# Rebalancing PSUM evacuation between ScalarE and VectorE, with a reordered TensorE slot and fewer filler matmuls, in a software-pipelined window-attention kernel

A Trainium2 kernel in raw Bass, reviewed for correctness before it was run.

## The reference

~~~python
import numpy as np
import jax
import jax.numpy as jnp
def _softmax(x, axis=-1):
    return jax.nn.softmax(x, axis=axis)
def _gelu(x):
    return jax.nn.gelu(x, approximate=True)
def _silu(x):
    return jax.nn.silu(x)
def _sigmoid(x):
    return jax.nn.sigmoid(x)
def _layernorm(x, axis=-1, eps=1e-05):
    m = jnp.mean(x, axis=axis, keepdims=True)
    v = jnp.var(x, axis=axis, keepdims=True)
    return (x - m) / jnp.sqrt(v + eps)
def _scatter_add(tgt, idx, src, axis=0):
    return tgt.at[idx].add(src)
def _segment_sum(src, seg, n):
    return jax.ops.segment_sum(src, seg, n)
kernel_name = 'mk_conv_preact_d1_conv_nhwc384_r2_fe2ccc'
def setup_inputs(seed: int=0):
    np.random.seed(seed)
    _w = jnp.asarray
    def _rec_inputs():
        import jax
        import jax.numpy as jnp
        _gk = jax.random.key(seed)
        x = -0.0001204 + 0.9999 * jax.random.normal(jax.random.fold_in(_gk, 1), (8, 56, 88, 192), jnp.float32)
        return x
    x = _rec_inputs()
    def _L0_conv_setup():
        import jax, jax.numpy as jnp
        import numpy as np
        WH, WW = (7, 11)
        NUM_HEADS = 8
        key = jax.random.key(seed)
        ks = jax.random.split(key, 5)
        B, H, W, C = (8, 56, 88, 192)
        x = jax.random.normal(ks[0], (B, H, W, C), dtype=jnp.float32)
        s = 1.0 / np.sqrt(C)
        qkv_w = jax.random.normal(ks[1], (C, 3 * C), dtype=jnp.float32) * s
        qkv_b = jax.random.normal(ks[2], (3 * C,), dtype=jnp.float32) * 0.02
        proj_w = jax.random.normal(ks[3], (C, C), dtype=jnp.float32) * s
        proj_b = jax.random.normal(ks[4], (C,), dtype=jnp.float32) * 0.02
        return {'x': x, 'qkv_w': qkv_w, 'qkv_b': qkv_b, 'proj_w': proj_w, 'proj_b': proj_b}
    _L0_conv_all = _L0_conv_setup()
    _L0_conv_in = {k: v for k, v in _L0_conv_all.items() if k in ('qkv_w', 'qkv_b', 'proj_w', 'proj_b')}
    del _L0_conv_all
    return {'x': x, 'L0_conv_qkv_w': _L0_conv_in['qkv_w'], 'L0_conv_qkv_b': _L0_conv_in['qkv_b'], 'L0_conv_proj_w': _L0_conv_in['proj_w'], 'L0_conv_proj_b': _L0_conv_in['proj_b']}
def reference(x, L0_conv_qkv_w, L0_conv_qkv_b, L0_conv_proj_w, L0_conv_proj_b):
    import jax
    import jax.numpy as jnp
    def _L0_conv_ref(x, qkv_w, qkv_b, proj_w, proj_b):
        import jax, jax.numpy as jnp
        import numpy as np
        WH, WW = (7, 11)
        NUM_HEADS = 8
        B, H, W, C = x.shape
        Wh, Ww = (WH, WW)
        nh = NUM_HEADS
        hd = C // nh
        pad_h = (Wh - H % Wh) % Wh
        pad_w = (Ww - W % Ww) % Ww
        xp = jnp.pad(x, ((0, 0), (0, pad_h), (0, pad_w), (0, 0)))
        Hp, Wp = (xp.shape[1], xp.shape[2])
        nH, nW = (Hp // Wh, Wp // Ww)
        xw = xp.reshape(B, nH, Wh, nW, Ww, C).transpose(0, 1, 3, 2, 4, 5)
        Bnw = B * nH * nW
        N = Wh * Ww
        xw = xw.reshape(Bnw, N, C)
        qkv = xw @ qkv_w + qkv_b
        q, k, v = jnp.split(qkv, 3, axis=-1)
        q = q.reshape(Bnw, N, nh, hd).transpose(0, 2, 1, 3)
        k = k.reshape(Bnw, N, nh, hd).transpose(0, 2, 1, 3)
        v = v.reshape(Bnw, N, nh, hd).transpose(0, 2, 1, 3)
        attn = jnp.einsum('bhnd,bhmd->bhnm', q, k) / jnp.sqrt(jnp.float32(hd)).astype(q.dtype)
        attn = jax.nn.softmax(attn, axis=-1)
        out = jnp.einsum('bhnm,bhmd->bhnd', attn, v)
        out = out.transpose(0, 2, 1, 3).reshape(Bnw, N, C)
        out = out @ proj_w + proj_b
        out = out.reshape(B, nH, nW, Wh, Ww, C).transpose(0, 1, 3, 2, 4, 5).reshape(B, Hp, Wp, C)
        if pad_h or pad_w:
            out = out[:, :H, :W, :]
        return out
    def _gn(v, G=32, eps=1e-05):
        B_, H_, W_, C_ = v.shape
        g = v.reshape(B_, H_, W_, G, C_ // G)
        m = jnp.mean(g, axis=(1, 2, 4), keepdims=True)
        s = jnp.var(g, axis=(1, 2, 4), keepdims=True)
        return ((g - m) / jnp.sqrt(s + eps)).reshape(v.shape)
    def _ln_c(v, eps=1e-06):
        m = jnp.mean(v, axis=-1, keepdims=True)
        s = jnp.var(v, axis=-1, keepdims=True)
        return (v - m) / jnp.sqrt(s + eps)
    def _ln_t(v, eps=1e-05):
        m = jnp.mean(v, axis=-1, keepdims=True)
        s = jnp.var(v, axis=-1, keepdims=True)
        return (v - m) / jnp.sqrt(s + eps)
    def _to_tokens(v):
        B_, H_, W_, C_ = v.shape
        return v.reshape(B_, H_ * W_, C_)
    def _from_tokens(t, like):
        return t.reshape(like.shape)
    x = x + _L0_conv_ref(_gn(x), L0_conv_qkv_w, L0_conv_qkv_b, L0_conv_proj_w, L0_conv_proj_b)
    return x
_drawn_inputs = setup_inputs
def setup_inputs(seed=0):
    import zlib
    import numpy as np
    out = dict(_drawn_inputs(seed))
    spreads = {}
    factors = {'L0_conv_qkv_b': 2.72, 'L0_conv_proj_b': 2.989}
    for name, (base, spread) in spreads.items():
        noise = np.random.default_rng([zlib.crc32(name.encode()), seed]).standard_normal(out[name].shape)
        drawn = base * np.exp(spread * noise) if base else spread * noise
        out[name] = jnp.asarray(drawn.astype(out[name].dtype))
    for name, factor in factors.items():
        out[name] = (out[name] * factor).astype(out[name].dtype)
    return out
~~~

## The kernel before

This version passed the check below.

~~~python
import math
from contextlib import ExitStack
import concourse.bass as bass
from concourse import mybir
F32 = mybir.dt.float32
F32R = mybir.dt.float32r
F16 = mybir.dt.float16
ALU = mybir.AluOpType
ACT = mybir.ActivationFunctionType
AXIS = mybir.AxisListType
RMAX = bass.bass_isa.ReduceOp.max
BATCH, HEIGHT, WIDTH, CH = 8, 56, 88, 192
WIN_H, WIN_W = 7, 11
TOK = WIN_H * WIN_W
TOKE = TOK + 1
HEADS, HD = 8, 24
GROUPS, GCH = 32, 6
EPS = 1e-5
NWC = WIDTH // WIN_W
STRIPS = 2
ROWS = STRIPS * WIN_H
PART = ROWS * NWC
BLOCKS = BATCH * HEIGHT // ROWS
BLOCKS_IMG = HEIGHT // ROWS
WINS = STRIPS * NWC
PAIRS = WINS // 2
N_PAIRS = BLOCKS * PAIRS
TILES = WIN_W
COLS = WINS * TOK
CA, CB = 128, CH - 128
ROW_G, NG, NJ = 32, 4, 2
AUG = HD + 1
STEP_TILES = [(0, 2), (2, 2), (4, 2), (6, 1), (7, 1), (8, 1), (9, 1), (10, 1)]
BODY = 2
SLOTS = BODY * PAIRS
LAST_IT = BLOCKS // BODY - 1
NORM_LEAD = PAIRS + 3
SPLIT_LEAD = PAIRS + 2
X_LEAD = PAIRS + 1
AV_LAG = 2
O_LAG = AV_LAG + 1
T_LAG = O_LAG + 1
P_LAG = PAIRS + O_LAG
Y_LAG = PAIRS - 1
V_BUFS = 4
FULL = 128
PAD = FULL - TOK
AUG_ONE = 32768.0
WARM = 2
MARGIN = 4.0
LOG_SHIFT = math.log(64.0)
A_HI, B_BOTH, A_LO = range(3)
def window_attention(nc, x, qkv_w, qkv_b, proj_w, proj_b, out):
    x_blk = x.rearrange("b (s r) (w c) d -> (b s) (r w) (c d)", r=ROWS, c=WIN_W)
    out_blk = out.rearrange("b (s r) (w c) d -> (b s) (r w) (c d)", r=ROWS, c=WIN_W)
    with ExitStack() as ctx:
        def sb(name, shape, dt=F32):
            return ctx.enter_context(nc.sbuf_tensor(name, shape, dt))
        def sem(name):
            return ctx.enter_context(nc.semaphore(name))
        ident = sb("ident", [128, 128])
        ident16 = sb("ident16", [128, 128], F16)
        ident_aug = sb("ident_aug", [TOK, TOKE], F32R)
        ones = sb("ones", [128, PART])
        wA, wB = sb("wA", [CA, 3 * CH]), sb("wB", [128, 3 * CH])
        pA, pB = sb("pA", [CA, CH]), sb("pB", [128, CH])
        PARTS = ("hiA", "loA", "hiB", "loB")
        wqk = {k: sb(f"wqk_{k}", [128, 4, NG, ROW_G], F16) for k in PARTS}
        wv = {k: sb(f"wv_{k}", [128, CH], F16) for k in PARTS}
        wp = {k: sb(f"wp_{k}", [128, CH], F16) for k in PARTS}
        b_qk, aug, zeros = sb("b_qk", [128, 4]), sb("aug", [128, 4]), sb("zeros", [128, 4])
        bvA, bvB, b_proj = sb("bvA", [CA, 1]), sb("bvB", [CB, 1]), sb("b_proj", [1, CH])
        bvA_rep, bvB_rep = sb("bvA_rep", [CA, PART]), sb("bvB_rep", [CB, PART])
        bias_out = sb("bias_out", [PART, CH])
        big_parts, big_own, big = sb("big_parts", [128, 4, 3]), sb("big_own", [128, 4]), sb("big", [128, 4])
        big_inv = sb("big_inv", [128, 4])
        exp_scale, out_scale, exp_shift = sb("exp_scale", [128, 1]), sb("out_scale", [128, 1]), sb("exp_shift", [128, 1])
        HALF = 2 * WIN_W
        x_stat = [sb(f"x_stat{h}", [PART, HALF, CH]) for h in range(2)]
        stat6 = sb("stat6", [PART, 2, GROUPS, 6])
        mean_all, var_all = sb("mean_all", [PART, BATCH * GROUPS]), sb("var_all", [PART, BATCH * GROUPS])
        rstd_all, newton = sb("rstd_all", [PART, BATCH * GROUPS]), sb("newton", [PART, BATCH * GROUPS])
        st_dev, st_sq = sb("st_dev", [PART, 2, GROUPS, 2]), sb("st_sq", [PART, 2, GROUPS, 2])
        st_sum = sb("st_sum", [PART, GROUPS])
        x_norm = [sb(f"x_norm{p}", [PART, TILES, CH]) for p in range(2)]
        x_split = [sb(f"x_split{p}", [PART, TILES, 2 * CH], F16) for p in range(2)]
        y_blk = [sb(f"y_blk{p}", [PART, TILES, CH]) for p in range(2)]
        xT = [sb(f"xT{p}", [128, 3, COLS + PAD], F16) for p in range(2)]
        oT = [sb(f"oT{p}", [128, 3, TILES, PART], F16) for p in range(2)]
        def sb_qk(name):
            return sb(name, [128, 4 * TOKE + PAD], F16)
        q_hi, q_lo = sb_qk("q_hi"), sb_qk("q_lo")
        k_hi = [sb_qk(f"k_hi{p}") for p in range(2)]
        k_lo = [sb_qk(f"k_lo{p}") for p in range(2)]
        v_hi = [sb(f"v_hi{p}", [TOK, 2 * HEADS, HD + 1], F16) for p in range(V_BUFS)]
        v_lo = [sb(f"v_lo{p}", [TOK, 2 * HEADS, HD + 1], F16) for p in range(V_BUFS)]
        neg_max = sb("neg_max", [TOK, 4, NG, ROW_G], F32R)
        probs = sb("probs", [TOK, NG * 4 * TOK])
        p_hi = [sb(f"p_hi{p}", [TOK, NG * 4 * TOK + PAD], F16) for p in range(2)]
        p_lo = [sb(f"p_lo{p}", [TOK, NG * 4 * TOK + PAD], F16) for p in range(2)]
        recip = sb("recip", [TOK, 2 * HEADS, 1])
        o_sb = [sb(f"o_sb{p}", [TOK, 2, CH]) for p in range(2)]
        o_split = sb("o_split", [TOK, 2, 2 * CH], F16)
        ps_s = ctx.enter_context(nc.psum_tensor("ps_s", [128, NG, 512], F32))
        ps_q = ctx.enter_context(nc.psum_tensor("ps_q", [128, 512], F32))
        ps_k = ctx.enter_context(nc.psum_tensor("ps_k", [128, 512], F32))
        ps_a = ctx.enter_context(nc.psum_tensor("ps_a", [128, 512], F32))
        ps_b = ctx.enter_context(nc.psum_tensor("ps_b", [128, 512], F32))
        ps_b16 = ps_b[:, :].bitcast(F16)
        pe_scores, pe_scoresT, pe_max = sem("pe_scores"), sem("pe_scoresT"), sem("pe_max_added")
        pe_q, pe_k, pe_v = sem("pe_q"), sem("pe_k"), sem("pe_v")
        pe_av, pe_oT, pe_proj, pe_xT = sem("pe_av"), sem("pe_oT"), sem("pe_proj"), sem("pe_xT")
        act_k, act_v, act_exp = sem("act_k"), sem("act_v"), sem("act_exp")
        act_p, act_o, act_oT, act_x = sem("act_p"), sem("act_o"), sem("act_oT"), sem("act_x")
        dve_max, dve_q_hi, dve_q = sem("dve_max"), sem("dve_q_hi"), sem("dve_q")
        dve_k, dve_v = sem("dve_k"), sem("dve_v")
        dve_norm, dve_recip = sem("dve_norm"), sem("dve_recip")
        dve_xT, dve_out = sem("dve_xT"), sem("dve_out")
        pool_p, pool_o, pool_x, pool_y = sem("pool_p"), sem("pool_o"), sem("pool_x"), sem("pool_y")
        dma_x = [sem(f"dma_x{p}") for p in range(2)]
        dma_y = [sem(f"dma_y{p}") for p in range(2)]
        dma_out = [sem(f"dma_out{p}") for p in range(2)]
        pool_centred, pool_norm, pool_passed = sem("pool_centred"), sem("pool_norm"), sem("pool_passed")
        dma_w, dma_bqk, dma_stat = sem("dma_w"), sem("dma_bqk"), [sem("dma_stat0"), sem("dma_stat1")]
        pool_const, setup_w = sem("pool_const"), sem("setup_w")
        weights_big = sem("weights_big")
        dve_stat, pe_stat, setup_chain = sem("dve_stat"), sem("pe_stat"), sem("setup_chain")
        stats_chain = sem("stats_chain")
        act_sqrt, stats_done, stat_read = sem("act_sqrt"), sem("stats_done"), sem("stat_read")
        pe_bias, setup_done = sem("pe_bias"), sem("setup_done")
        def reach(eng, semaphore, count):
            if isinstance(count, int) and count <= 0:
                return
            eng.wait_ge(semaphore, count)
        def exists(index, limit=N_PAIRS):
            return not isinstance(index, int) or 0 <= index < limit
        def parity(s):
            return (s // PAIRS) % 2
        def slots(eng, slot):
            for s in range(-NORM_LEAD, SLOTS):
                slot(0, s)
            with eng.Fori(1, LAST_IT) as it:
                base = eng.snap(it * SLOTS)
                for s in range(SLOTS):
                    slot(base, s)
            for s in range(SLOTS + P_LAG):
                slot(LAST_IT * SLOTS, s)
        def x_step(bufs, s):
            t0, n = STEP_TILES[s % PAIRS]
            return bufs[parity(s)][:, t0:t0 + n, :]
        def xT_tokens(buf, chunk, c):
            v = xT[buf][:, chunk, 0:COLS].rearrange("p (t w c r) -> p t w c r", t=STRIPS, w=NWC, c=WIN_W)
            return v[:, :, :, c, :]
        def xT_psum(chunk, c):
            at = (3 * c + chunk) * PART
            return ps_b16[:, at:at + PART].rearrange("p (t r w) -> p t w r", t=STRIPS, r=WIN_H)
        def oT_tokens(buf, chunk, pair):
            strip, w = 2 * pair // NWC, 2 * pair % NWC
            v = oT[buf][:, chunk, :, :].rearrange("p c (t r w) -> p t w c r", t=STRIPS, r=WIN_H)
            return v[:, strip, w:w + 2, :, :]
        def oT_psum(chunk):
            at = 2 * chunk * TOKE
            return ps_b16[:, at:at + 2 * TOKE].rearrange("p (w n) -> p w n", w=2)[:, :, 0:TOK]\
                .rearrange("p w (c r) -> p w c r", c=WIN_W)
        def scores(row0=0):
            return ps_s[row0:row0 + TOK, :, 0:4 * TOKE].rearrange("p g (a n) -> p g a n", a=4)[:, :, :, 0:TOK]
        def by_window(t, j):
            return t[:, 2 * j * TOKE:2 * (j + 1) * TOKE].rearrange("p (w n) -> p w n", w=2)[:, :, 0:TOK]
        block = ctx.enter_context(nc.Block())
        @block.sync
        def _(sp):
            sp.dma_start(wA[:, :], qkv_w[0:CA, :]).then_inc(dma_w, 16)
            sp.dma_start(wB[0:CB, :], qkv_w[CA:CH, :]).then_inc(dma_w, 16)
            sp.dma_start(wB[CB:128, :], qkv_w[CA:CH, :]).then_inc(dma_w, 16)
            sp.dma_start(pA[:, :], proj_w[0:CA, :]).then_inc(dma_w, 16)
            sp.dma_start(pB[0:CB, :], proj_w[CA:CH, :]).then_inc(dma_w, 16)
            sp.dma_start(pB[CB:128, :], proj_w[CA:CH, :]).then_inc(dma_w, 16)
            v_bias = qkv_b[2 * CH:3 * CH].rearrange("(c a) -> c a", a=1)
            sp.dma_start(bvA[:, :], v_bias[0:CA, :]).then_inc(dma_w, 16)
            sp.dma_start(bvB[:, :], v_bias[CA:CH, :]).then_inc(dma_w, 16)
            sp.dma_start(b_proj[:, :], proj_b.rearrange("(a c) -> a c", a=1)).then_inc(dma_w, 16)
            sp.wait_ge(pool_const, 6)
            qk_bias = qkv_b[0:2 * CH].rearrange("(sj g d) -> g d sj", g=NG, d=HD)
            for g in range(NG):
                sp.dma_start(b_qk[ROW_G * g:ROW_G * g + HD, :], qk_bias[g, :, :],
                             allow_slow_non_contiguous=True).then_inc(dma_bqk, 16)
                sp.dma_start(aug[ROW_G * g:ROW_G * g + HD, 2:4], zeros[ROW_G * g:ROW_G * g + HD, 0:2])\
                    .then_inc(dma_bqk, 16)
            def load_half(b, h, reads):
                reach(sp, stat_read, reads)
                src = x_blk[bass.ds(b * BLOCKS_IMG + 2 * h, 2), :, :].rearrange("s p f -> p s f")
                sp.dma_start(x_stat[h][:, :, :].rearrange("p (s c) d -> p s (c d)", s=2), src)\
                    .then_inc(dma_stat[h], 16)
            for h in range(2):
                load_half(0, h, 0)
            with sp.Fori(1, BATCH) as b:
                reads = sp.snap(b * 2)
                for h in range(2):
                    load_half(b, h, reads + (h - 1))
            def load_x(c, par, count):
                reach(sp, pool_x, count)
                sp.dma_start(x_norm[par][:, :, :].rearrange("p c d -> p (c d)"), x_blk[c, :, :])\
                    .then_inc(dma_x[par], 16)
            def store_y(c, par, rows_done):
                reach(sp, dve_out, rows_done)
                sp.dma_start(out_blk[c, :, :], y_blk[par][:, :, :].rearrange("p c d -> p (c d)"))\
                    .then_inc(dma_out[par], 16)
            def load_y(c, par, stored):
                reach(sp, dma_out[par], stored)
                sp.dma_start(y_blk[par][:, :, :].rearrange("p c d -> p (c d)"), x_blk[c, :, :])\
                    .then_inc(dma_y[par], 16)
            def step(base, blk, c):
                now = base + blk * PAIRS
                par = blk % 2
                if exists(now + 2 * PAIRS):
                    load_x(c + 2, par, now + PAIRS)
                if exists(now - 2 * PAIRS):
                    store_y(c - 2, par, now - PAIRS)
                if exists(now):
                    load_y(c, par, base + (blk // 2) * 16)
            for blk in range(-2, BODY):
                step(0, blk, blk)
            with sp.Fori(1, LAST_IT) as it:
                base = sp.snap(it * SLOTS)
                first = sp.snap(it * BODY)
                for blk in range(BODY):
                    step(base, blk, first + blk)
            for blk in range(BODY + 2):
                step(LAST_IT * SLOTS, blk, LAST_IT * BODY + blk)
            for p in range(2):
                sp.wait_ge(dma_out[p], 16 * (BLOCKS // 2))
        @block.gpsimd
        def _(pool):
            nc.gpsimd.memset(ident[:, :], 0.0).then_inc(pool_const, 1)
            nc.gpsimd.memset(b_qk[:, :], 0.0).then_inc(pool_const, 1)
            nc.gpsimd.memset(zeros[:, :], 0.0).then_inc(pool_const, 1)
            nc.gpsimd.memset(aug[:, 0:2], 0.0).then_inc(pool_const, 1)
            nc.gpsimd.memset(aug[:, 2:4], AUG_ONE).then_inc(pool_const, 1)
            nc.gpsimd.memset(ones[:, :], 1.0).then_inc(pool_const, 1)
            pool.wait_ge(pool_const, 6)
            nc.gpsimd.affine_select(out=ident[:, :], in_=ident[:, :], compare_op=ALU.not_equal, fill=1.0,
                                    base=0, pattern=[[-1, 128]], channel_multiplier=1).then_inc(pool_const, 1)
            pool.wait_ge(weights_big, 1)
            nc.gpsimd.partition_all_reduce(big[:, :], big_own[:, :], 128, RMAX).then_inc(weights_big, 1)
            pool.wait_ge(stats_done, 1)
            pool.wait_ge(setup_done, 1)
            def passed(semaphore, count):
                reach(pool, semaphore, count)
                pool.sem_inc(pool_passed, 1)
            def of_group(table, b, n):
                row = table[:, bass.ds(b * GROUPS, GROUPS)]
                return row.unsqueeze(1).unsqueeze(3).broadcast_to([PART, n, GROUPS, GCH])
            def slot(base, s, image):
                i = base + s
                if exists(i - 1):
                    reach(pool, act_p, i)
                    reach(pool, pe_av, i - 2)
                    nc.gpsimd.tensor_tensor(p_lo[(s - 1) % 2][:, 0:16 * TOK], probs[:, :], p_hi[(s - 1) % 2][:, 0:16 * TOK],
                                            ALU.subtract).then_inc(pool_p, 1)
                if exists(i - O_LAG):
                    reach(pool, act_o, i - O_LAG + 1)
                    nc.gpsimd.tensor_tensor(o_split[:, :, CH:2 * CA], o_sb[(s - O_LAG) % 2][:, :, CA:CH], o_split[:, :, CA:CH],
                                            ALU.subtract)
                    nc.gpsimd.tensor_tensor(o_split[:, :, 2 * CA:3 * CA], o_sb[(s - O_LAG) % 2][:, :, 0:CA], o_split[:, :, 0:CA],
                                            ALU.subtract).then_inc(pool_o, 1)
                if exists(i + SPLIT_LEAD):
                    reach(pool, act_x, i + SPLIT_LEAD + 1)
                    x3, xs = x_step(x_norm, s + SPLIT_LEAD), x_step(x_split, s + SPLIT_LEAD)
                    nc.gpsimd.tensor_tensor(xs[:, :, CH:2 * CA], x3[:, :, CA:CH], xs[:, :, CA:CH], ALU.subtract)
                    nc.gpsimd.tensor_tensor(xs[:, :, 2 * CA:3 * CA], x3[:, :, 0:CA], xs[:, :, 0:CA], ALU.subtract)\
                        .then_inc(pool_x, 1)
                ahead = (s + NORM_LEAD) // PAIRS
                if exists(i + NORM_LEAD) and (s + NORM_LEAD) % PAIRS == 0:
                    reach(pool, dma_x[ahead % 2], base + 16 * (ahead // 2) + 16)
                if exists(i - Y_LAG):
                    r = s - Y_LAG
                    if r % PAIRS == 0:
                        reach(pool, dma_y[parity(r)], base + (r // SLOTS) * 16 + 16)
                    y = x_step(y_blk, r)
                    bias = bias_out[:, :].unsqueeze(1).broadcast_to([PART, STEP_TILES[r % PAIRS][1], CH])
                    nc.gpsimd.tensor_tensor(y, y, bias, ALU.add).then_inc(pool_y, 1)
                if exists(i + NORM_LEAD):
                    n = STEP_TILES[(s + NORM_LEAD) % PAIRS][1]
                    x4 = x_step(x_norm, s + NORM_LEAD).rearrange("p c (g k) -> p c g k", k=GCH)
                    b = image(ahead)
                    nc.gpsimd.tensor_tensor(x4, x4, of_group(mean_all, b, n), ALU.subtract).then_inc(pool_centred, 1)
                    passed(pool_centred, i + NORM_LEAD + 1)
                    nc.gpsimd.tensor_tensor(x4, x4, of_group(rstd_all, b, n), ALU.mult).then_inc(pool_norm, 1)
            for s in range(-NORM_LEAD, SLOTS):
                slot(0, s, lambda ahead: ahead // BLOCKS_IMG)
            with pool.Fori(1, LAST_IT) as it:
                base = pool.snap(it * SLOTS)
                b_now, b_after = pool.snap(it // 2), pool.snap((it + 1) // 2)
                for s in range(SLOTS):
                    slot(base, s, lambda ahead: b_now if ahead < BODY else b_after)
            for s in range(SLOTS + P_LAG):
                slot(LAST_IT * SLOTS, s, lambda ahead: BATCH - 1)
        @block.scalar
        def _(act):
            act.wait_ge(dve_stat, 2 * BATCH + 1)
            nc.scalar.activation(rstd_all[:, :], var_all[:, :], ACT.Sqrt).then_inc(act_sqrt, 1)
            act.wait_ge(setup_done, 1)
            def slot(base, s):
                i = base + s
                if exists(i - 1):
                    reach(act, act_exp, i)
                    reach(act, pe_av, i - 2)
                    nc.scalar.activation(p_hi[(s - 1) % 2][:, 0:16 * TOK], probs[:, :], ACT.Copy).then_inc(act_p, 1)
                if exists(i - T_LAG):
                    o = s - T_LAG
                    reach(act, pe_oT, i - T_LAG + 1)
                    for chunk in range(3):
                        last = nc.scalar.activation(oT_tokens(parity(o), chunk, o % PAIRS), oT_psum(chunk), ACT.Copy)
                    last.then_inc(act_oT, 1)
                if exists(i - O_LAG):
                    reach(act, dve_norm, i - O_LAG + 1)
                    nc.scalar.activation(o_split[:, :, 0:CH], o_sb[(s - O_LAG) % 2][:, :, :], ACT.Copy)\
                        .then_inc(act_o, 1)
                if exists(i + 1):
                    reach(act, pe_k, i + 2)
                    for j in range(NJ):
                        last = nc.scalar.activation(by_window(k_hi[(s + 1) % 2], j), by_window(ps_k, j),
                                                    ACT.Identity, bias=b_qk[:, 2 + j:3 + j])
                    last.then_inc(act_k, 1)
                if exists(i + SPLIT_LEAD):
                    reach(act, pool_norm, i + SPLIT_LEAD + 1)
                    x_s = s + SPLIT_LEAD
                    nc.scalar.activation(x_step(x_split, x_s)[:, :, 0:CH], x_step(x_norm, x_s), ACT.Copy)\
                        .then_inc(act_x, 1)
                if exists(i):
                    reach(act, pe_scoresT, i + 1)
                    reach(act, pool_p, i)
                    nc.scalar.activation(probs[:, :].rearrange("p (g a n) -> p g a n", g=NG, a=4), scores(),
                                         ACT.Exp, bias=exp_shift[0:TOK, :], scale=exp_scale[0:TOK, :])\
                        .then_inc(act_exp, 1)
                if exists(i + 1):
                    reach(act, pe_v, i + 2)
                    nc.scalar.activation(v_hi[(s + 1) % V_BUFS][:, :, 0:HD],
                                         ps_a[0:TOK, 0:2 * CH].rearrange("p (h d) -> p h d", d=HD),
                                         ACT.Copy).then_inc(act_v, 1)
            slots(act, slot)
        @block.vector
        def _(dve):
            chained = [0]
            def link(instruction):
                chained[0] += 1
                instruction.then_inc(setup_chain, 1)
                dve.wait_ge(setup_chain, chained[0])
            tt, ts = nc.vector.tensor_tensor, nc.vector.tensor_scalar
            for k in PARTS:
                nc.vector.memset(wqk[k][:, :, :, :], 0.0)
            nc.vector.memset(neg_max[:, :, :, :].bitcast(mybir.dt.uint32), 0)
            nc.vector.memset(exp_shift[:, :], LOG_SHIFT)
            for p in range(V_BUFS):
                nc.vector.memset(v_hi[p][:, :, HD:HD + 1], 1.0)
                nc.vector.memset(v_lo[p][:, :, HD:HD + 1], 0.0)
            for t in (q_hi, q_lo, *k_hi, *k_lo):
                nc.vector.memset(t[:, :], 0.0)
            for t in (*p_lo, *p_hi):
                nc.vector.memset(t[:, NG * 4 * TOK:], 0.0)
            for p in range(2):
                last = nc.vector.memset(xT[p][:, :, COLS:], 0.0)
            link(last)
            dve.wait_ge(dma_w, 9 * 16)
            dve.wait_ge(dma_bqk, 2 * NG * 16)
            link(nc.vector.memset(big_parts[:, :, :], 0.0))
            def magnitude(kind, n, t):
                return nc.vector.tensor_reduce(big_parts[:, kind, n:n + 1], t, AXIS.X, ALU.max,
                                               apply_absolute_value=True)
            for kind in range(3):
                magnitude(kind, 0, wA[:, kind * CH:(kind + 1) * CH])
                last = magnitude(kind, 1, wB[:, kind * CH:(kind + 1) * CH])
            magnitude(3, 0, pA[:, :])
            magnitude(3, 1, pB[:, :])
            for kind in range(2):
                last = magnitude(kind, 2, b_qk[:, 2 * kind:2 * kind + 2])
            link(last)
            link(ts(big_parts[:, 0:2, 2:3], big_parts[:, 0:2, 2:3], 1.0 / 64, None, ALU.mult))
            link(nc.vector.tensor_reduce(big_own[:, :], big_parts[:, :, :], AXIS.X, ALU.max))
            link(ts(big_own[:, :], big_own[:, :], 1e-30, None, ALU.max))
            ts(big_own[:, 0:2], big_own[:, 0:2], MARGIN, None, ALU.mult).then_inc(weights_big, 1)
            dve.wait_ge(weights_big, 2)
            link(nc.vector.reciprocal(big_inv[:, :], big[:, :]))
            link(tt(exp_scale[:, :], big[:, 0:1], big[:, 1:2], ALU.mult))
            link(ts(exp_scale[:, :], exp_scale[:, :], float(HD) ** -0.5, None, ALU.mult))
            link(tt(out_scale[:, :], big[:, 2:3], big[:, 3:4], ALU.mult))
            for kind in range(2):
                b2 = b_qk[:, 2 * kind:2 * kind + 2]
                link(nc.vector.scalar_tensor_tensor(out=b2, in0=b2, scalar=big_inv[:, kind:kind + 1],
                                                    in1=aug[:, 2 * kind:2 * kind + 2], op0=ALU.mult, op1=ALU.add))
            nc.vector.tensor_copy(bvA_rep[:, :], bvA[:, 0:1].broadcast_to([CA, PART]))
            nc.vector.tensor_copy(bvB_rep[:, :], bvB[:, 0:1].broadcast_to([CB, PART])).then_inc(setup_w, 1)
            dve.wait_ge(pe_bias, 1)
            link(nc.vector.tensor_copy(bias_out[:, :], ps_a[0:PART, 0:CH]))
            for kind in range(3):
                for w in (wA, wB):
                    part = w[:, kind * CH:(kind + 1) * CH]
                    link(ts(part, part, big_inv[:, kind:kind + 1], None, ALU.mult))
            for w in (pA, pB):
                link(ts(w[:, :], w[:, :], big_inv[:, 3:4], None, ALU.mult))
            def spread(t):
                return t[:, :, :, :].rearrange("p a g e -> p (a g) e")[:, :, 0:HD]
            def heads(w):
                return w[:, 0:2 * CH].rearrange("p (h d) -> p h d", d=HD)
            for src, hi, lo in ((heads(wA), spread(wqk["hiA"]), spread(wqk["loA"])),
                                (heads(wB), spread(wqk["hiB"]), spread(wqk["loB"])),
                                (wA[:, 2 * CH:], wv["hiA"][:, :], wv["loA"][:, :]),
                                (wB[:, 2 * CH:], wv["hiB"][:, :], wv["loB"][:, :]),
                                (pA[:, :], wp["hiA"][:, :], wp["loA"][:, :]),
                                (pB[:, :], wp["hiB"][:, :], wp["loB"][:, :])):
                link(nc.vector.tensor_copy(hi, src))
                link(tt(lo, src, hi, ALU.subtract))
            dve.wait_ge(pool_const, 7)
            link(nc.vector.tensor_copy(ident16[:, :], ident[:, :]))
            ts(ident_aug[:, :], ident[0:TOK, 0:TOKE], 1.0 / AUG_ONE, None, ALU.mult).then_inc(setup_w, 1)
            n_part = HALF * GCH // 2
            mean_v = stat6[:, :, :, :].rearrange("p h g (e t) -> p h g e t", e=2)[:, :, :, :, 1]
            m2_v = stat6[:, :, :, :].rearrange("p h g (e t) -> p h g e t", e=2)[:, :, :, :, 2]
            STEPS = 6
            def stats_of(b):
                done = [0]
                def step(instruction):
                    done[0] += 1
                    instruction.then_inc(stats_chain, 1)
                    dve.wait_ge(stats_chain, b * STEPS + done[0])
                for h in range(2):
                    dve.wait_ge(dma_stat[h], b * 16 + 16)
                    for g in range(GROUPS):
                        last = nc.vector.bn_stats(stat6[:, h, g, :], x_stat[h][:, :, GCH * g:GCH * (g + 1)])
                    last.then_inc(stat_read, 1)
                dve.wait_ge(pe_stat, b * 2 + 1)
                step(nc.vector.tensor_reduce(st_sum[:, :], stat_sum_view(), AXIS.XY, ALU.add))
                mean_b = mean_all[:, bass.ds(b * GROUPS, GROUPS)]
                step(ts(mean_b, st_sum[:, :], 1.0 / (4 * PART), None, ALU.mult))
                step(tt(st_dev[:, :, :, :], mean_v,
                        mean_b.unsqueeze(1).unsqueeze(3).broadcast_to([PART, 2, GROUPS, 2]), ALU.subtract))
                step(tt(st_sq[:, :, :, :], st_dev[:, :, :, :], st_dev[:, :, :, :], ALU.mult))
                nc.vector.scalar_tensor_tensor(out=st_dev[:, :, :, :], in0=st_sq[:, :, :, :], scalar=float(n_part),
                                               in1=m2_v, op0=ALU.mult, op1=ALU.add).then_inc(dve_stat, 2)
                dve.wait_ge(pe_stat, b * 2 + 2)
                step(nc.vector.tensor_reduce(st_sum[:, :], stat_sum_view(), AXIS.XY, ALU.add))
                step(ts(var_all[:, bass.ds(b * GROUPS, GROUPS)], st_sum[:, :], 1.0 / (4 * PART * n_part), EPS,
                        ALU.mult, ALU.add))
            def stat_sum_view():
                return ps_b[0:PART, 0:4 * GROUPS].rearrange("p (h g e) -> p g h e", h=2, g=GROUPS)
            with dve.Fori(0, BATCH) as b:
                stats_of(b)
            nc.vector.nop().then_inc(dve_stat, 1)
            dve.wait_ge(act_sqrt, 1)
            link(nc.vector.reciprocal(rstd_all[:, :], rstd_all[:, :]))
            link(tt(newton[:, :], rstd_all[:, :], rstd_all[:, :], ALU.mult))
            link(tt(newton[:, :], newton[:, :], var_all[:, :], ALU.mult))
            link(ts(newton[:, :], newton[:, :], -0.5, 1.5, ALU.mult, ALU.add))
            tt(rstd_all[:, :], rstd_all[:, :], newton[:, :], ALU.mult).then_inc(stats_done, 1)
            nc.vector.nop().then_inc(setup_done, 1)
            def lo_part(dst, psum, hi, bias=None):
                if bias is None:
                    return tt(dst, psum, hi, ALU.subtract)
                return nc.vector.scalar_tensor_tensor(out=dst, in0=psum, scalar=bias, in1=hi,
                                                      op0=ALU.add, op1=ALU.subtract)
            def slot(base, s):
                i = base + s
                if exists(i):
                    reach(dve, pe_scores, i + 1)
                    nc.vector.tensor_reduce(neg_max[:, :, :, HD:HD + 1].rearrange("p a g e -> p g (a e)"),
                                            scores(), AXIS.X, ALU.max, negate=True).then_inc(dve_max, 1)
                if exists(i):
                    reach(dve, pe_max, i + 1)
                    for j in range(NJ):
                        last = lo_part(by_window(q_lo, j), by_window(ps_q, j), by_window(q_hi, j), b_qk[:, j:j + 1])
                    last.then_inc(dve_q, 1)
                if exists(i + 1):
                    reach(dve, act_k, i + 2)
                    k_now = (s + 1) % 2
                    for j in range(NJ):
                        last = lo_part(by_window(k_lo[k_now], j), by_window(ps_k, j), by_window(k_hi[k_now], j),
                                       b_qk[:, 2 + j:3 + j])
                    last.then_inc(dve_k, 1)
                if exists(i - AV_LAG):
                    reach(dve, pe_av, i - AV_LAG + 1)
                    reach(dve, pool_o, i - AV_LAG - 1)
                    av = ps_a[0:TOK, 0:2 * HEADS * (HD + 1)].rearrange("p (h e) -> p h e", e=HD + 1)
                    nc.vector.reciprocal(recip[:, :, :], av[:, :, HD:HD + 1]).then_inc(dve_recip, 1)
                    reach(dve, dve_recip, i - AV_LAG + 1)
                    tt(o_sb[(s - AV_LAG) % 2][:, :, :].rearrange("p w (h d) -> p (w h) d", d=HD), av[:, :, 0:HD],
                       recip[:, :, :].broadcast_to([TOK, 2 * HEADS, HD]), ALU.mult).then_inc(dve_norm, 1)
                if exists(i - P_LAG):
                    r = s - P_LAG
                    reach(dve, pe_proj, i - P_LAG + 1)
                    reach(dve, pool_y, i - P_LAG + 1)
                    y = x_step(y_blk, r)
                    nc.vector.scalar_tensor_tensor(
                        out=y, in0=ps_b[0:PART, 0:STEP_TILES[r % PAIRS][1] * CH].rearrange("p (c d) -> p c d", d=CH),
                        scalar=out_scale[0:PART, :], in1=y, op0=ALU.mult, op1=ALU.add).then_inc(dve_out, 1)
                if exists(i + 1):
                    reach(dve, pe_q, i + 2)
                    for j in range(NJ):
                        last = ts(by_window(q_hi, j), by_window(ps_q, j), b_qk[:, j:j + 1], None, ALU.add)
                    last.then_inc(dve_q_hi, 1)
                if exists(i + X_LEAD):
                    reach(dve, pe_xT, i + X_LEAD + 1)
                    t0, n = STEP_TILES[(s + X_LEAD) % PAIRS]
                    for c in range(n):
                        for chunk in range(3):
                            last = nc.vector.tensor_copy(xT_tokens(parity(s + X_LEAD), chunk, t0 + c),
                                                         xT_psum(chunk, c))
                    last.then_inc(dve_xT, 1)
                if exists(i + 1):
                    v_now = (s + 1) % V_BUFS
                    reach(dve, act_v, i + 2)
                    lo_part(v_lo[v_now][:, :, 0:HD], ps_a[0:TOK, 0:2 * CH].rearrange("p (h d) -> p h d", d=HD),
                            v_hi[v_now][:, :, 0:HD]).then_inc(dve_v, 1)
            slots(dve, slot)
        @block.tensor
        def _(pe):
            mm = nc.tensor.matmul
            pe.wait_ge(setup_w, 1)
            mm(ps_a[0:PART, 0:CH], bvA_rep[:, :], pA[:, :], start=True, stop=False)
            mm(ps_a[0:PART, 0:CH], bvB_rep[:, :], pB[0:CB, :], start=False, stop=False)
            mm(ps_a[0:PART, 0:CH], ones[0:1, :], b_proj[:, :], start=False, stop=True).then_inc(pe_bias, 1)
            mean_v = stat6[:, :, :, :].rearrange("p h g (e t) -> p (h g) e t", e=2)[:, :, :, 1]
            with pe.Fori(0, BATCH) as b:
                pe.wait_ge(stat_read, b * 2 + 2)
                mm(ps_b[0:PART, 0:4 * GROUPS].rearrange("p (a e) -> p a e", e=2), ones[0:PART, :], mean_v,
                   start=True, stop=True).then_inc(pe_stat, 1)
                pe.wait_ge(dve_stat, b * 2 + 2)
                mm(ps_b[0:PART, 0:4 * GROUPS], ones[0:PART, :],
                   st_dev[:, :, :, :].rearrange("p h g e -> p (h g e)"), start=True, stop=True).then_inc(pe_stat, 1)
            pe.wait_ge(setup_w, 2)
            pe.wait_ge(setup_done, 1)
            def products(dst, pairs, first=True, closes=True):
                for n, (lhsT, rhs) in enumerate(pairs):
                    last = mm(dst, lhsT, rhs, start=first and n == 0, stop=closes and n == len(pairs) - 1,
                              skip_group_check=True)
                return last
            def chunks(t, w, rows_are_tokens):
                both = ((t[:, A_HI, :], w["hiA"]), (t[:, A_HI, :], w["loA"]), (t[:, A_LO, :], w["hiA"]),
                        (t[:, B_BOTH, :], w["hiB"]), (t[0:CB, B_BOTH, :], w["loB"][0:CB, :]))
                return both if rows_are_tokens else tuple((b, a) for a, b in both)
            def qk_projection(bank, which, j, s):
                at = 2 * (s % PAIRS) * TOK
                tokens = xT[parity(s)][:, :, at:at + 2 * TOK]
                w = {k: wqk[k][:, 2 * which + j, :, :].rearrange("p g e -> p (g e)") for k in PARTS}
                return products(by_window(bank, j), chunks(tokens, w, False), first=j == 0)
            def attention_output(s, w):
                v_now, p_now = s % V_BUFS, s % 2
                for j in range(NJ):
                    for g in range(NG):
                        h, at = HEADS * w + NG * j + g, (4 * g + 2 * w + j) * TOK
                        last = products(ps_a[:, h * (HD + 1):(h + 1) * (HD + 1)], (
                            (p_hi[p_now][:, at:at + FULL], v_hi[v_now][:, h, :]),
                            (p_hi[p_now][:, at:at + FULL], v_lo[v_now][:, h, :]),
                            (p_lo[p_now][:, at:at + FULL], v_hi[v_now][:, h, :])))
                return last
            def keep_busy(bank, n):
                w = wqk["hiA"]
                for _ in range(n):
                    mm(bank, w[:, 0, :, :].rearrange("p g e -> p (g e)"), w[:, :, :, :].rearrange("p a g e -> p (a g e)"),
                       start=True, stop=True)
            def rows(g):
                return slice(ROW_G * g, ROW_G * g + AUG)
            def transposed_scores(s, w):
                k_now = s % 2
                for j in range(NJ):
                    a, at = (2 * j + w) * TOKE, (2 * w + j) * TOKE
                    for n, (k, q) in enumerate(((k_hi[k_now], q_hi), (k_lo[k_now], q_hi), (k_hi[k_now], q_lo))):
                        for g in range(NG):
                            last = mm(ps_s[:, g, at:at + TOK], k[rows(g), a:a + FULL], q[rows(g), a:a + TOK],
                                      start=n == 0, stop=n == 2)
                return last
            def slot(base, s):
                i = base + s
                if exists(i):
                    reach(pe, dve_q_hi, i + 1)
                    reach(pe, act_k, i + 1)
                    reach(pe, act_exp, i)
                    for w in range(2):
                        for j in range(NJ):
                            a, at = (2 * j + w) * TOKE, (2 * w + j) * TOKE
                            for g in range(NG):
                                last = mm(ps_s[:, g, at:at + TOK], q_hi[rows(g), a:a + FULL],
                                          k_hi[s % 2][rows(g), a:a + TOK], start=True, stop=True)
                    last.then_inc(pe_scores, 1)
                if exists(i - T_LAG):
                    reach(pe, pool_o, i - T_LAG + 1)
                    if exists(i - 1 + X_LEAD):
                        reach(pe, dve_xT, i + X_LEAD)
                    else:
                        reach(pe, dve_out, i - P_LAG)
                    for chunk in range(3):
                        for w in range(2):
                            at = (2 * chunk + w) * TOKE
                            last = nc.tensor.transpose(ps_b16[:, at:at + TOK],
                                                       o_split[:, w, chunk * 128:(chunk + 1) * 128],
                                                       ident16[0:TOK, 0:TOK])
                    last.then_inc(pe_oT, 1)
                if exists(i + 1):
                    if (s + 1) % PAIRS == 0:
                        reach(pe, dve_xT, i + 1 + PAIRS)
                    reach(pe, dve_k, i + 1)
                    qk_projection(ps_k, 1, 0, s + 1)
                if exists(i - AV_LAG):
                    reach(pe, pool_p, i - AV_LAG + 1)
                    if exists(i):
                        reach(pe, dve_v, i + 1)
                    else:
                        reach(pe, dve_norm, i - AV_LAG)
                    keep_busy(ps_a[:, :], 1)
                    attention_output(s - AV_LAG, 0)
                if exists(i + 1):
                    qk_projection(ps_k, 1, 1, s + 1).then_inc(pe_k, 1)
                if exists(i - AV_LAG):
                    attention_output(s - AV_LAG, 1).then_inc(pe_av, 1)
                if exists(i):
                    reach(pe, dve_max, i + 1)
                    for w in range(2):
                        for j in range(NJ):
                            at = (2 * j + w) * TOKE
                            last = mm(ps_q[:, at:at + TOKE],
                                      neg_max[:, 2 * w + j, :, :].rearrange("p g e -> p (g e)"), ident_aug[:, :],
                                      start=False, stop=True, skip_group_check=True)
                    last.then_inc(pe_max, 1)
                if exists(i - P_LAG):
                    if exists(i - T_LAG):
                        reach(pe, act_oT, i - T_LAG + 1)
                    else:
                        reach(pe, dve_out, i - P_LAG)
                    r = s - P_LAG
                    t0, n = STEP_TILES[r % PAIRS]
                    for c in range(n):
                        weights = {k: wp[k][:, :] for k in PARTS}
                        last = products(ps_b[0:PART, c * CH:(c + 1) * CH],
                                        chunks(oT[parity(r)][:, :, t0 + c, :], weights, True))
                    last.then_inc(pe_proj, 1)
                if exists(i):
                    keep_busy(ps_s[:, 0, :], WARM)
                    reach(pe, dve_q, i + 1)
                    transposed_scores(s, 0)
                    transposed_scores(s, 1).then_inc(pe_scoresT, 1)
                if exists(i + 1):
                    reach(pe, dve_q, i + 1)
                    qk_projection(ps_q, 0, 0, s + 1)
                    qk_projection(ps_q, 0, 1, s + 1).then_inc(pe_q, 1)
                if exists(i + X_LEAD):
                    reach(pe, dve_out, i - P_LAG + 1)
                    if not exists(i - P_LAG):
                        reach(pe, act_oT, i - T_LAG + 1)
                        reach(pe, dve_xT, i + X_LEAD)
                    x_s = s + X_LEAD
                    reach(pe, pool_x, i + X_LEAD + 1)
                    t0, n = STEP_TILES[x_s % PAIRS]
                    for c in range(n):
                        for chunk in range(3):
                            at = (3 * c + chunk) * PART
                            last = nc.tensor.transpose(ps_b16[:, at:at + PART],
                                                       x_split[parity(x_s)][:, t0 + c, chunk * 128:(chunk + 1) * 128],
                                                       ident16[0:PART, 0:PART])
                    last.then_inc(pe_xT, 1)
                if exists(i + 1):
                    if exists(i - AV_LAG):
                        reach(pe, dve_norm, i - AV_LAG + 1)
                    else:
                        reach(pe, dve_v, i + 1)
                    buf, pair = parity(s + 1), (s + 1) % PAIRS
                    for w in range(2):
                        at = (2 * pair + w) * TOK
                        weights = {k: wv[k][:, :] for k in PARTS}
                        last = products(ps_a[:, w * CH:(w + 1) * CH],
                                        chunks(xT[buf][:, :, at:at + FULL], weights, True))
                    last.then_inc(pe_v, 1)
            slots(pe, slot)
def kernel(x, L0_conv_qkv_w, L0_conv_qkv_b, L0_conv_proj_w, L0_conv_proj_b):
    import numpy as np
    import concourse.bacc as bacc
    from concourse.bass_utils import run_bass_kernel_spmd
    nc = bacc.Bacc("TRN2", target_bir_lowering=False, num_devices=1)
    given = {"x": x, "qkv_w": L0_conv_qkv_w, "qkv_b": L0_conv_qkv_b, "proj_w": L0_conv_proj_w, "proj_b": L0_conv_proj_b}
    arrays = {f"in_{name}": np.ascontiguousarray(a) for name, a in given.items()}
    args = [nc.dram_tensor(name, a.shape, mybir.dt.from_np(a.dtype), kind="ExternalInput").ap()
            for name, a in arrays.items()]
    out = nc.dram_tensor("out", (BATCH, HEIGHT, WIDTH, CH), F32, kind="ExternalOutput").ap()
    window_attention(nc, *args, out)
    result = run_bass_kernel_spmd(nc, [arrays], core_ids=[0])
    return result.results[0]["out"]
~~~

## The change

The change evens out the engines of the pipelined attention loop. ScalarE takes over the copies of the transposed input from PSUM into `xT`, and VectorE makes both the high and the low fp16 halves of V straight from `ps_a`. TensorE's slot is reordered so that the output transposes follow the first half of the attention product and the input transposes come last. With useful work filling those waits, the filler matmul on `ps_a` goes away and `WARM` falls from 2 to 1.

~~~diff
--- before.py
+++ after.py
@@ -45,9 +45,9 @@
 V_BUFS = 4
 FULL = 128
 PAD = FULL - TOK
 AUG_ONE = 32768.0
-WARM = 2
+WARM = 1
 MARGIN = 4.0
 LOG_SHIFT = math.log(64.0)
 A_HI, B_BOTH, A_LO = range(3)
 def window_attention(nc, x, qkv_w, qkv_b, proj_w, proj_b, out):
@@ -109,14 +109,14 @@
         ps_b16 = ps_b[:, :].bitcast(F16)
         pe_scores, pe_scoresT, pe_max = sem("pe_scores"), sem("pe_scoresT"), sem("pe_max_added")
         pe_q, pe_k, pe_v = sem("pe_q"), sem("pe_k"), sem("pe_v")
         pe_av, pe_oT, pe_proj, pe_xT = sem("pe_av"), sem("pe_oT"), sem("pe_proj"), sem("pe_xT")
-        act_k, act_v, act_exp = sem("act_k"), sem("act_v"), sem("act_exp")
+        act_k, act_exp, act_xT = sem("act_k"), sem("act_exp"), sem("act_xT")
         act_p, act_o, act_oT, act_x = sem("act_p"), sem("act_o"), sem("act_oT"), sem("act_x")
         dve_max, dve_q_hi, dve_q = sem("dve_max"), sem("dve_q_hi"), sem("dve_q")
-        dve_k, dve_v = sem("dve_k"), sem("dve_v")
+        dve_k, dve_v_hi, dve_v = sem("dve_k"), sem("dve_v_hi"), sem("dve_v")
         dve_norm, dve_recip = sem("dve_norm"), sem("dve_recip")
-        dve_xT, dve_out = sem("dve_xT"), sem("dve_out")
+        dve_out = sem("dve_out")
         pool_p, pool_o, pool_x, pool_y = sem("pool_p"), sem("pool_o"), sem("pool_x"), sem("pool_y")
         dma_x = [sem(f"dma_x{p}") for p in range(2)]
         dma_y = [sem(f"dma_y{p}") for p in range(2)]
         dma_out = [sem(f"dma_out{p}") for p in range(2)]
@@ -332,13 +332,16 @@
                     reach(act, pool_p, i)
                     nc.scalar.activation(probs[:, :].rearrange("p (g a n) -> p g a n", g=NG, a=4), scores(),
                                          ACT.Exp, bias=exp_shift[0:TOK, :], scale=exp_scale[0:TOK, :])\
                         .then_inc(act_exp, 1)
-                if exists(i + 1):
-                    reach(act, pe_v, i + 2)
-                    nc.scalar.activation(v_hi[(s + 1) % V_BUFS][:, :, 0:HD],
-                                         ps_a[0:TOK, 0:2 * CH].rearrange("p (h d) -> p h d", d=HD),
-                                         ACT.Copy).then_inc(act_v, 1)
+                if exists(i + X_LEAD):
+                    reach(act, pe_xT, i + X_LEAD + 1)
+                    t0, n = STEP_TILES[(s + X_LEAD) % PAIRS]
+                    for c in range(n):
+                        for chunk in range(3):
+                            last = nc.scalar.activation(xT_tokens(parity(s + X_LEAD), chunk, t0 + c),
+                                                        xT_psum(chunk, c), ACT.Copy)
+                    last.then_inc(act_xT, 1)
             slots(act, slot)
         @block.vector
         def _(dve):
             chained = [0]
@@ -496,21 +499,15 @@
                     reach(dve, pe_q, i + 2)
                     for j in range(NJ):
                         last = ts(by_window(q_hi, j), by_window(ps_q, j), b_qk[:, j:j + 1], None, ALU.add)
                     last.then_inc(dve_q_hi, 1)
-                if exists(i + X_LEAD):
-                    reach(dve, pe_xT, i + X_LEAD + 1)
-                    t0, n = STEP_TILES[(s + X_LEAD) % PAIRS]
-                    for c in range(n):
-                        for chunk in range(3):
-                            last = nc.vector.tensor_copy(xT_tokens(parity(s + X_LEAD), chunk, t0 + c),
-                                                         xT_psum(chunk, c))
-                    last.then_inc(dve_xT, 1)
                 if exists(i + 1):
                     v_now = (s + 1) % V_BUFS
-                    reach(dve, act_v, i + 2)
-                    lo_part(v_lo[v_now][:, :, 0:HD], ps_a[0:TOK, 0:2 * CH].rearrange("p (h d) -> p h d", d=HD),
-                            v_hi[v_now][:, :, 0:HD]).then_inc(dve_v, 1)
+                    v_psum = ps_a[0:TOK, 0:2 * CH].rearrange("p (h d) -> p h d", d=HD)
+                    reach(dve, pe_v, i + 2)
+                    nc.vector.tensor_copy(v_hi[v_now][:, :, 0:HD], v_psum).then_inc(dve_v_hi, 1)
+                    reach(dve, dve_v_hi, i + 2)
+                    lo_part(v_lo[v_now][:, :, 0:HD], v_psum, v_hi[v_now][:, :, 0:HD]).then_inc(dve_v, 1)
             slots(dve, slot)
         @block.tensor
         def _(pe):
             mm = nc.tensor.matmul
@@ -580,12 +577,24 @@
                             for g in range(NG):
                                 last = mm(ps_s[:, g, at:at + TOK], q_hi[rows(g), a:a + FULL],
                                           k_hi[s % 2][rows(g), a:a + TOK], start=True, stop=True)
                     last.then_inc(pe_scores, 1)
+                if exists(i + 1):
+                    if (s + 1) % PAIRS == 0:
+                        reach(pe, act_xT, i + 1 + PAIRS)
+                    reach(pe, dve_k, i + 1)
+                    qk_projection(ps_k, 1, 0, s + 1)
+                if exists(i - AV_LAG):
+                    reach(pe, pool_p, i - AV_LAG + 1)
+                    if exists(i):
+                        reach(pe, dve_v, i + 1)
+                    else:
+                        reach(pe, dve_norm, i - AV_LAG)
+                    attention_output(s - AV_LAG, 0)
                 if exists(i - T_LAG):
                     reach(pe, pool_o, i - T_LAG + 1)
                     if exists(i - 1 + X_LEAD):
-                        reach(pe, dve_xT, i + X_LEAD)
+                        reach(pe, act_xT, i + X_LEAD)
                     else:
                         reach(pe, dve_out, i - P_LAG)
                     for chunk in range(3):
                         for w in range(2):
@@ -593,21 +602,8 @@
                             last = nc.tensor.transpose(ps_b16[:, at:at + TOK],
                                                        o_split[:, w, chunk * 128:(chunk + 1) * 128],
                                                        ident16[0:TOK, 0:TOK])
                     last.then_inc(pe_oT, 1)
-                if exists(i + 1):
-                    if (s + 1) % PAIRS == 0:
-                        reach(pe, dve_xT, i + 1 + PAIRS)
-                    reach(pe, dve_k, i + 1)
-                    qk_projection(ps_k, 1, 0, s + 1)
-                if exists(i - AV_LAG):
-                    reach(pe, pool_p, i - AV_LAG + 1)
-                    if exists(i):
-                        reach(pe, dve_v, i + 1)
-                    else:
-                        reach(pe, dve_norm, i - AV_LAG)
-                    keep_busy(ps_a[:, :], 1)
-                    attention_output(s - AV_LAG, 0)
                 if exists(i + 1):
                     qk_projection(ps_k, 1, 1, s + 1).then_inc(pe_k, 1)
                 if exists(i - AV_LAG):
                     attention_output(s - AV_LAG, 1).then_inc(pe_av, 1)
@@ -640,23 +636,8 @@
                 if exists(i + 1):
                     reach(pe, dve_q, i + 1)
                     qk_projection(ps_q, 0, 0, s + 1)
                     qk_projection(ps_q, 0, 1, s + 1).then_inc(pe_q, 1)
-                if exists(i + X_LEAD):
-                    reach(pe, dve_out, i - P_LAG + 1)
-                    if not exists(i - P_LAG):
-                        reach(pe, act_oT, i - T_LAG + 1)
-                        reach(pe, dve_xT, i + X_LEAD)
-                    x_s = s + X_LEAD
-                    reach(pe, pool_x, i + X_LEAD + 1)
-                    t0, n = STEP_TILES[x_s % PAIRS]
-                    for c in range(n):
-                        for chunk in range(3):
-                            at = (3 * c + chunk) * PART
-                            last = nc.tensor.transpose(ps_b16[:, at:at + PART],
-                                                       x_split[parity(x_s)][:, t0 + c, chunk * 128:(chunk + 1) * 128],
-                                                       ident16[0:PART, 0:PART])
-                    last.then_inc(pe_xT, 1)
                 if exists(i + 1):
                     if exists(i - AV_LAG):
                         reach(pe, dve_norm, i - AV_LAG + 1)
                     else:
@@ -667,8 +648,23 @@
                         weights = {k: wv[k][:, :] for k in PARTS}
                         last = products(ps_a[:, w * CH:(w + 1) * CH],
                                         chunks(xT[buf][:, :, at:at + FULL], weights, True))
                     last.then_inc(pe_v, 1)
+                if exists(i + X_LEAD):
+                    reach(pe, dve_out, i - P_LAG + 1)
+                    if not exists(i - P_LAG):
+                        reach(pe, act_oT, i - T_LAG + 1)
+                        reach(pe, act_xT, i + X_LEAD)
+                    x_s = s + X_LEAD
+                    reach(pe, pool_x, i + X_LEAD + 1)
+                    t0, n = STEP_TILES[x_s % PAIRS]
+                    for c in range(n):
+                        for chunk in range(3):
+                            at = (3 * c + chunk) * PART
+                            last = nc.tensor.transpose(ps_b16[:, at:at + PART],
+                                                       x_split[parity(x_s)][:, t0 + c, chunk * 128:(chunk + 1) * 128],
+                                                       ident16[0:PART, 0:PART])
+                    last.then_inc(pe_xT, 1)
             slots(pe, slot)
 def kernel(x, L0_conv_qkv_w, L0_conv_qkv_b, L0_conv_proj_w, L0_conv_proj_b):
     import numpy as np
     import concourse.bacc as bacc
~~~

## The check

The check is the build for the chip, then a run in the instruction-level simulator with its race detector on. The run must end, and the outputs must be finite and agree with the reference within bounds. The ways it can end:

A. it passes
B. a data race: two accesses to the same memory (SBUF, PSUM or DRAM) that nothing orders, a PSUM bank conflict among them
C. a semaphore race: a wait that different increments can meet, or an increment or clear that is not ordered with a wait and can change what the wait sees
D. deadlock or hang: instructions wait on each other for ever, whether the build finds the cycle, the simulator stops, or the run times out
E. NaN or inf turns up in an output or on the way
F. wrong values: finite, but they differ from the reference by more than the check allows
G. a read of memory that was never written or still holds another tile's data, or an access out of bounds
H. the build refuses the kernel: no space, an operand or instruction that the hardware rules do not allow, or a check of the builder such as low-precision accumulation
I. the chip stops the program with an error

## The review, before the run

The constants are PAIRS = 8, N_PAIRS = 256, X_LEAD = 9, AV_LAG = 2, T_LAG = 4 and P_LAG = 11. Slots i run from -11 to 266.

**`ps_b` (least trusted).** Three TensorE writers share this bank: output transposes, projection and input transposes. ScalarE now evacuates two of them and VectorE one.
- Output transposes at slot i wait `reach(pe, act_xT, i + X_LEAD)`. That count, i+9, is reached by the `xT` copy of step i+8 in ScalarE's slot i-1.
- From i = 248 no input step remains, and the wait becomes `dve_out >= i-11`, which is the projection of slot i-1. At i = 247 the wait is still `act_xT >= 256`, the final count.
- The projection waits `act_oT >= i-3`, and from slot 260 on `dve_out >= i-11`.
- Input transposes wait `dve_out >= i-10`. For i < 11 they wait `act_oT >= i-3` and `act_xT >= i+9` instead.

Every evacuation is therefore complete before the next write. The ScalarE and VectorE reads of the bank are ordered through TensorE.

**`xT`.** ScalarE writes it and TensorE reads it.
- Read after write: at `(s + 1) % PAIRS == 0` TensorE waits `act_xT >= i+9`, which covers all eight steps of the block. The 128-column reads run into later windows of the same complete block, or into the zeroed pad (1155 + 128 = 1283 = COLS + PAD).
- Write after read: the first step of block b is written in slot 8b-9, after `pe_xT` of that slot. The last read of block b-2 is the V projection of pair 8b-9, in slot 8b-10. This is safe.

**`ps_a` and V.** VectorE alone now reads `ps_a`.
- The attention product waits `dve_v >= i+1`, and the V projection waits `dve_norm >= i-1`. The tail uses `dve_norm >= i-2`.
- The new read of `v_hi` just after its write on the same engine is guarded by `reach(dve, dve_v_hi, i + 2)`. Pair i+1 brings that counter to i+2, and only that instruction increments it.
- `v_hi` buffer (i+1)%4 was last read for pair i-3 by TensorE in slot i-1, before the `pe_v` of slot i that VectorE waits on.
- The ones column at HD is not overwritten.

**ScalarE's lost `pe_v` wait.** Slots 247 to 254 now have neither the `pe_v` nor a `pe_xT` wait. Each ScalarE write still has its own guard:
- `p_hi` by `pe_av >= i-2`;
- `oT` and `o_split` by `pe_oT >= i-3`, with the `o_split` write issued after that wait;
- `k_hi` by `pe_k >= i+2`;
- `probs` by `pool_p >= i`.

VectorE's lost `pe_xT` wait guarded only the removed copies. Its other writes wait on `pe_scores`, `pe_max`, `act_k`, `pe_av`, `pool_o`, `pe_proj`, `pool_y`, `pe_q` or `pe_v`.

**Deadlock.** ScalarE's last wait in slot i is `pe_xT >= i+10`.
- That transpose follows the V projection. The projection needs VectorE's normalisation, hence `act_k >= i+2` and `pe_av >= i-1`, all produced earlier in slot i.
- It also needs `dve_out`, which VectorE makes before it waits for `pe_q` and `pe_v`, and `pool_x >= i+10`, from GpSimd's slot i-1.
- The moved output transposes need only results of slot i-1 and earlier TensorE work. No cycle appears.
- At start-up, the eight copies of slots -9 to -2 raise `act_xT` to 8, exactly what slot -1 awaits.

**Removed fillers.** `attention_output` opens every head's group with `start=True`, so it never relied on the filler clearing `ps_a`. Readers touch columns 0:384 and 0:400 only, all freshly written. The filler left on `ps_s` still follows the `dve_max` wait.

**Accumulation in `ps_k`.** The second half starts with `first=False` and depends on the bits cleared by the first half. The transposes now placed between them touch only `ps_b`. The Trainium skill's PSUM page says the clear acts on one bank, so nothing disturbs `ps_k`.

**Operands and numerics.** ScalarE already reads fp16 data from `ps_b16` with three free dimensions for `oT`, so the new copy is of an accepted kind. The fp16 copy is exact. The V low half is still taken against the stored high half. No reference to `dve_xT` or `act_v` remains.

Chances: A 92%, B 3%, C 0.5%, D 1.5%, E 0.5%, F 1%, G 0.5%, H 0.9%, I 0.1%.

Forecast: A

## The result

The version passed the check.

## Why

The only runs shown are two passes, one of each version. The explanation below comes from the code. The slips it names are not run.

**`ps_b`.** Output transposes, projection and input transposes all write this bank. ScalarE drains the first and third, VectorE the second.
- In slot i the output transposes wait `reach(pe, act_xT, i + X_LEAD)`, count i+9. ScalarE reaches that count with the copy of step i+8, at the end of its slot i-1.
- The projection waits `reach(pe, act_oT, i - T_LAG + 1)`, and from slot 260 on `reach(pe, dve_out, i - P_LAG)`.
- The input transposes wait `reach(pe, dve_out, i - P_LAG + 1)`. While no projection exists they wait on `act_oT` and `act_xT` instead.

Each drain therefore finishes before the next write, and the two readers are ordered through TensorE. A count one lower would let an output transpose overwrite step i+8 during its copy, except in slots with `(s + 1) % PAIRS == 0`, where the `xT` wait earlier in the slot already asks for i+9. A count one higher would hang: the output transposes stand earlier in the TensorE slot than the input transposes of step i+9, so TensorE would wait for a copy of data it has yet to produce.

**`ps_a` and V.** VectorE is now the only reader in the loop.
- `reach(dve, pe_v, i + 2)` opens the read.
- `reach(dve, dve_v_hi, i + 2)` separates the write of `v_hi` from its use in `lo_part`. Pair i+1 brings that counter to exactly i+2.
- Up to slot 255 TensorE starts the next attention product only after `reach(pe, dve_v, i + 1)`; in slots 256 and 257, which follow no new V read, it waits on `dve_norm`. The increment sits on the second VectorE instruction, which follows the `dve_v_hi` wait, so the signal covers both halves.

Without the `dve_v_hi` wait, program order alone would stand between write and read. The Trainium skill's page "VectorE: DVE Perf Modes" reports stale same-engine reads in that situation.

**`xT`.** The first copy of block b, in slot 8b-9, overwrites block b-2. The last reader of block b-2 is the V projection of pair 8b-9, in slot 8b-10. The copy also waits for `pe_xT` of slot 8b-9, which TensorE issues later. In the other direction, `reach(pe, act_xT, i + 1 + PAIRS)` admits a block only when all eight steps are copied. In slot -1 it asks for 8, and slots -9 to -2 supply 8.

**Place of the ScalarE copy.** In ScalarE's slot, `act_k` and `act_exp` come before the wait on `pe_xT`. In TensorE's slot, the V projection comes before the input transposes. In VectorE's slot, the wait on `act_k` comes before `dve_norm`. If the copy stood ahead of the `act_k` work, ScalarE would wait for the transposes, TensorE would wait at the V projection for `dve_norm`, and VectorE would wait for `act_k`. The chosen place avoids that cycle.

**`o_split`.** It has one buffer, and its reader moved later. ScalarE still waits `reach(act, pe_oT, i - T_LAG + 1)` before it writes `o_split`, and GpSimd writes after `act_o`.

**Fillers.** Each head's group in `attention_output` opens with `start=True`, and each transposed-score group uses `start=n == 0`. No result needed the removed matmuls. VectorE reads columns 0:384 or 0:400 of `ps_a`, all freshly written.

**Not settled.** No run isolates any one wait, so the evidence does not show which are strictly needed. No timing is shown, so neither does it show whether the rebalancing helps.

## On a chip

Nothing shown is a chip run, so the speed effect of the new engine split and of fewer fillers is open. The Trainium skill's page "TensorE: Matmul & The Clock Gate" says the array clock depends on recent activity, which a correctness pass does not measure. The code orders every changed `ps_a` and `ps_b` access by semaphore, so no bank collision is expected there.

## The review in hindsight

The forecast was right. The deciding step was the trace of `ps_b`, where the review matched each of the three TensorE writers to the drain before it: "That count, i+9, is reached by the `xT` copy of step i+8 in ScalarE's slot i-1." It also checked the two ends, slots 247 and 248 and the slots below 11, where the waits change form. The deadlock trace then followed ScalarE's new last wait back through VectorE and GpSimd to work done earlier in the same slot or in slot i-1.

One simplification is real but harmless. "the V projection waits `dve_norm >= i-1`" holds only from slot 2 on. In slots 0 and 1 the `else` branch waits `dve_v >= i+1`, which also protects `ps_a`. The reuse of `x_split`, whose reader moved within the TensorE slot, was not listed. It is double-buffered by block: block b is first written in slot 8b-10, and the last read of block b-2 is in slot 8b-18.

## What to carry to other kernels

When a PSUM evacuation moves from one engine to another, list every writer and reader of that bank in slot order and check that each write waits on the counter of the engine that now reads the data before it, with the count worked out at the start, in the steady state and in the tail. When two dependent instructions come to sit on the same Vector engine, keep a semaphore between them, since program order does not make the read safe. When a wait moves within one engine's slot, follow it back through the other engines and confirm that all it needs is produced earlier in code order. Before removing a filler matmul, check that the groups after it open with their own start flag.
